# A change to a kernel

A Trainium2 kernel in Tile. Each change is traced through the code before it is run; then its result is given, and at the end why.

## The inputs

From the reference program:

~~~python
kernel_name = 'mk_gnn_resnorm_d1_gnn_768_125b85'
~~~

The reference program's inputs, by name, type and shape:

~~~text
x: float32 [10000, 768]
src: int32 [170000]
dst: int32 [170000]
L0_gnn_W1: float32 [768, 1024]
L0_gnn_a_src1: float32 [4, 256]
L0_gnn_a_dst1: float32 [4, 256]
L0_gnn_b1: float32 [1024]
L0_gnn_g1: float32 [1024]
L0_gnn_be1: float32 [1024]
L0_gnn_Wr1: float32 [768, 1024]
L0_gnn_br1: float32 [1024]
L0_gnn_W2: float32 [1024, 768]
L0_gnn_a_src2: float32 [1, 768]
L0_gnn_a_dst2: float32 [1, 768]
L0_gnn_b2: float32 [768]
L0_gnn_g2: float32 [768]
L0_gnn_be2: float32 [768]
L0_gnn_Wr2: float32 [1024, 768]
L0_gnn_br2: float32 [768]
~~~

## The kernel

This version passes the check below. Parts that the changes do not touch are left out, as marked.

~~~python
import itertools
import math
from contextlib import ExitStack, contextmanager
import concourse.bass as bass
import concourse.tile as tile
from concourse import mybir
from concourse._compat import with_exitstack
from concourse.bass import ds
from concourse.masks import make_identity
F32 = mybir.dt.float32
I32 = mybir.dt.int32
AF = mybir.ActivationFunctionType
OP = mybir.AluOpType
AX = mybir.AxisListType
P = 128
BANK = 512
BIG = 1.0e30
SLOPE = 0.2
EPS = 1e-5
NO_NODE = 1 << 20
DEGREES = 64
LISTS = 4
G = 4
RING1 = 28
RING2 = 40
LEAD = 3
ON_PE1 = 2
ON_PE = 3
def chunk_counts(n_edges):
    used = n_edges // P + 1
    return used, -(-used // P) * P + G
def slot_counts(n_nodes, n_edges):
    rate = max(n_edges / n_nodes - 1.0, 0.1)
    tails, term, below = [], math.exp(-rate), 0.0
    for k in range(DEGREES):
        below += term
        tails.append(max(n_nodes * (1.0 - below), 0.0))
        term *= rate / (k + 1)
    counts = []
    for t in range(-(-n_nodes // P)):
        room = t * P if t else 0.002
        k = next((k for k, m in enumerate(tails)
                  if m + 4.0 * math.sqrt(m * (1.0 - m / n_nodes)) * (t > 0) <= room), DEGREES - 3)
        counts.append(min(k + 1, DEGREES - 2))
    return counts
@with_exitstack
def gnn_kernel(ctx, tc, x, x_cols, src, dst, src_col, dst_col, W1, a_src1, a_dst1, b1, g1, be1, Wr1, br1,
# ... lines 48 to 52 left out
    C1, C2 = H1 * DH1, H2 * DH2
    R1, R2 = C1 + 2 * H1, C2 + 2 * H2
    NT = -(-N // P)
    NP = NT * P
    NCH = src_col.shape[1]
    NA = dst.shape[0] // (P * P)
    CAPS = slot_counts(N, n_edges)
    SLOTS = [c + 1 for c in CAPS]
    FIRST = [sum(SLOTS[:t]) for t in range(NT)]
    PSUM = bass.MemoryType.PSUM
    K0, K1 = D0 // P, C1 // P
    dram = ctx.enter_context(tc.tile_pool(name="dram", bufs=1, space=bass.MemoryType.DRAM))
    table1 = dram.tile([NP + 1, R1], F32, name="table1")
    table2 = dram.tile([NP + 1, R2], F32, name="table2")
    res2 = dram.tile([NP, C2], F32, name="res2")
    h1_d = dram.tile([NT, P, C1], F32, name="h1_d")
    shift = dram.tile([1, C2], F32, name="shift")
    order_d = [dram.tile([NP, 4], I32, name=f"order{i}_d") for i in range(LISTS)]
    consts = ctx.enter_context(tc.tile_pool(name="consts", bufs=1))
    ps_big = ctx.enter_context(tc.tile_pool(name="ps_big", bufs=2, space=PSUM))
    ps_tr = None
    @contextmanager
    def psum_for_transposes():
        nonlocal ps_tr
        with tc.tile_pool(name="ps_tr", bufs=2, space=PSUM) as ps_tr:
            yield
    ident = consts.tile([P, P], F32, name="ident")
    make_identity(nc, ident)
    node = consts.tile([P, P], F32, name="node")
    nc.gpsimd.iota(node, pattern=[[1, P]], base=0, channel_multiplier=0,
                   allow_small_or_imprecise_dtypes=True)
    eps = consts.tile([P, 1], F32, name="eps")
    nc.vector.memset(eps, EPS)
    slots = consts.tile([P, FIRST[-1] + SLOTS[-1]], I32, name="slots")
    order = consts.tile([P, NT], I32, name="order")
    fits = consts.tile([1, 1], I32, name="fits")
    lift = consts.tile([P, 1], F32, name="lift")
    def spread(pool, v, name):
        n = v.shape[-1] if len(v.shape) == 1 else v.shape[0] * v.shape[1]
        b = pool.tile([P, n], F32, name=name)
        nc.scalar.dma_start(b, bass.AP(tensor=v.tensor, offset=v.offset, ap=[[0, P], [1, n]]))
        return b
    def weights(pool, w, name, more=0):
        k, n = w.shape
        s = pool.tile([P, k // P, n + more], F32, name=name)
        nc.sync.dma_start(s[:, :, :n], w.rearrange("(k p) n -> p k n", p=P))
        return s
    def transposed(pool, a, n, name):
        k = n // P
        aT = pool.tile([P, k, P], F32, name=name)
        for j in range(0, k, BANK // P):
            m = min(BANK // P, k - j)
            p = ps_tr.tile([P, BANK // P, P], F32, name="tr")
            for i in range(m):
                nc.tensor.transpose(p[:, i, :], a[:, (j + i) * P:(j + i + 1) * P], ident)
            nc.scalar.copy(aT[:, j:j + m, :], p[:, :m, :])
        return aT
    def product(aT, w, n):
        k = w.shape[1]
        p = ps_big.tile([P, 2 * BANK], F32, name="big")
        for c in range(0, n, BANK):
            e = min(n, c + BANK)
            for j in range(k):
                nc.tensor.matmul(p[:, c:e], aT[:, j, :], w[:, j, c:e], start=(j == 0), stop=(j == k - 1))
        return p
    def inverse_deviation(pool, a, n):
        k = -(-n // BANK)
        st = pool.tile([P, k, 6], F32, name="st")
        for j in range(k):
            nc.vector.bn_stats(st[:, j, :], a[:, j * (n // k):(j + 1) * (n // k)])
        mv = pool.tile([P, 2], F32, name="mv")
        nc.vector.bn_aggr(mv, st.rearrange("p k s -> p (k s)"))
        sd = pool.tile([P, 1], F32, name="sd")
        nc.scalar.activation(sd, mv[:, 1:2], AF.Sqrt, bias=eps)
        nc.vector.reciprocal(sd, sd)
        return mv[:, 0:1], sd
    def leaky(to, a):
        nc.vector.scalar_tensor_tensor(to, a, SLOPE, a, op0=OP.mult, op1=OP.max)
    def prepare():
        with tc.tile_pool(name="prep", bufs=1, side="right") as pool, \
                tc.tile_pool(name="prep2", bufs=2, side="right") as pool2:
            rows = pool.tile([P, NA, P], I32, name="rows")
            nc.sync.dma_start(rows, bass.AP(tensor=dst.tensor, offset=0, ap=[[P, P], [P * P, NA], [1, P]]))
            nxt = pool.tile([P, NA, P], I32, name="nxt")
            nc.sync.dma_start(nxt, bass.AP(tensor=dst.tensor, offset=1, ap=[[P, P], [P * P, NA], [1, P]]))
            info = pool.tile([P, NT, 4], I32, name="info")
            nc.vector.memset(info, 0)
            for d in order_d:
                nc.sync.dma_start(d.rearrange("(p j) f -> p (j f)", p=P), info.rearrange("p j f -> p (j f)"))
            fall = pool2.tile([P, NA * P], F32, name="less", bufs=1).rearrange("p (a e) -> p a e", e=P)
            nc.vector.tensor_tensor(fall, rows, nxt, op=OP.subtract)
            wrong = pool.tile([P, 3], F32, name="wrong")
            nc.vector.reduce_max(wrong[:, 0:1], fall.rearrange("p a e -> p (a e)"), axis=AX.X)
            last = pool.tile([P, NA], F32, name="last")
            nc.vector.tensor_copy(last, rows[:, :, P - 1])
            most = pool.tile([P, NA, P], F32, name="most")
            for a in range(NA):
                p = ps_tr.tile([P, BANK // P, P], F32, name="tr")
                nc.tensor.transpose(p[:, 0, :], last[:, a:a + 1].to_broadcast([P, P]), ident)
                nc.vector.tensor_copy(most[:, a, :], p[:, 0, :])
            NB = NT + 1
            ids = pool.tile([P, NB], F32, name="ids")
            nc.gpsimd.iota(ids, pattern=[[1, NB]], base=0, channel_multiplier=NT,
                           allow_small_or_imprecise_dtypes=True)
            whole = pool.tile([P, NB], F32, name="whole")
            rest = pool.tile([P, NB], F32, name="rest")
            at = pool.tile([P, NB], I32, name="at")
            W, STEP = 8, 3
            yield
            def remainder(j, m, chunk):
                below = pool2.tile([P, STEP, P], F32, name="below", bufs=1)
                nc.vector.tensor_tensor(below[:, :m], chunk[:, :m],
                                        ids[:, j:j + m, None].to_broadcast([P, m, P]), op=OP.is_lt)
                nc.vector.reduce_sum(rest[:, j:j + m], below[:, :m], axis=AX.X)
            asked = []
            for j in range(0, NB, STEP):
                m = min(STEP, NB - j)
                for i in range(j, j + m):
                    less = pool2.tile([P, NA * P], F32, name="less", bufs=1)
# ... lines 172 to 174 left out
                chunk = pool2.tile([P, STEP, P], I32, name="chunk")
                for i in range(m):
                    nc.gpsimd.indirect_dma_start(
                        out=chunk[:, i, :], out_offset=None, in_=dst.rearrange("(c e) o -> c (e o)", e=P),
                        in_offset=bass.IndirectOffsetOnAxis(ap=at[:, j + i:j + i + 1], axis=0))
                for r in asked:
                    remainder(*r)
# ... lines 182 to 185 left out
            first = pool.tile([P, NB], F32, name="first")
            nc.vector.scalar_tensor_tensor(first, whole, float(P), rest, op0=OP.mult, op1=OP.add)
            count = pool.tile([P, NT], F32, name="count")
            nc.vector.tensor_sub(count, first[:, 1:], first[:, :NT])
            nc.vector.reduce_max(wrong[:, 1:2], count, axis=AX.X)
            nc.vector.tensor_scalar_add(wrong[:, 1:2], wrong[:, 1:2], float(2 - DEGREES))
            D = DEGREES
            real = pool.tile([P, NT], F32, name="real")
            nc.vector.tensor_scalar(real, ids[:, :NT], float(N), None, op0=OP.is_lt)
            key = pool.tile([P, NT], F32, name="key")
            nc.vector.scalar_tensor_tensor(key, count, 1.0, real, op0=OP.add, op1=OP.mult)
            nc.vector.tensor_scalar(key, key, 0.0, float(D - 1), op0=OP.max, op1=OP.min)
            hot = pool.tile([P, NT, D], F32, name="hot")
            nc.vector.tensor_tensor(hot, key[:, :, None].to_broadcast([P, NT, D]),
                                    node[:, None, :D].to_broadcast([P, NT, D]), op=OP.is_equal)
            before = pool.tile([P, NT + 1, D], F32, name="before")
# ... lines 202 to 206 left out
            ones = pool.tile([P, P], F32, name="ones")
            nc.vector.memset(ones, 1.0)
            number = pool.tile([P, 1], F32, name="number")
            nc.gpsimd.iota(number, pattern=[[0, 1]], base=0, channel_multiplier=1,
                           allow_small_or_imprecise_dtypes=True)
            lower = pool.tile([P, P], F32, name="lower")
            nc.vector.tensor_scalar(lower, node, number, None, op0=OP.is_gt)
            yield
            p = ps_tr.tile([P, BANK // P, P], F32, name="tr")
            nc.tensor.matmul(p[:, 0, :D], ones, before[:, NT, :], start=True, stop=True)
            each = pool.tile([P, D], F32, name="each")
# ... lines 218 to 220 left out
            while s < D:
                more = pool.tile([P, D], F32, name=f"more{s}")
# ... lines 223 to 226 left out
            rank = pool.tile([P, NT], F32, name="rank")
            for j in range(0, NT, W):
                m = min(W, NT - j)
                p = ps_tr.tile([P, BANK // P, P], F32, name="tr").rearrange("p a b -> p (a b)")
                nc.tensor.matmul(p[:, :m * D], lower, hot[:, j:j + m, :], start=True, stop=False)
                nc.tensor.matmul(p[:, :m * D], ones, before[:, j:j + m, :], start=False, stop=True)
                place = pool2.tile([P, W, D], F32, name="place", bufs=1)
                nc.vector.tensor_tensor(place[:, :m], p[:, :m * D].rearrange("p (m d) -> p m d", d=D),
                                        base[:, None, :].to_broadcast([P, m, D]), op=OP.add)
                nc.vector.tensor_mul(place[:, :m], place[:, :m], hot[:, j:j + m, :])
                nc.vector.reduce_sum(rank[:, j:j + m], place[:, :m], axis=AX.X)
                if j // W % 2:
                    yield
            to = pool.tile([P, NT], I32, name="to")
            nc.vector.tensor_copy(to, rank)
            facts = pool.tile([P, NT, 4], I32, name="facts")
# ... lines 243 to 245 left out
            for j in range(NT):
                nc.gpsimd.indirect_dma_start(
                    out=order_d[j % LISTS][:, :], out_offset=bass.IndirectOffsetOnAxis(ap=to[:, j:j + 1], axis=0),
                    in_=facts[:, j, :], in_offset=None)
                if j % 10 == 9:
# ... lines 251 to 253 left out
            sorted_ = pool.tile([P, NT, 4], I32, name="sorted_")
            others = [pool.tile([P, NT, 4], I32, name=n) for n in ("rows", "nxt", "info")]
# ... lines 256 to 260 left out
            for other in others:
                nc.vector.tensor_add(sorted_, sorted_, other)
            nc.vector.tensor_copy(order, sorted_[:, :, 0])
            begin = pool.tile([P, NT], I32, name="begin")
            nc.vector.tensor_copy(begin, sorted_[:, :, 1])
            filled = pool.tile([P, NT], F32, name="filled")
            nc.vector.tensor_copy(filled, sorted_[:, :, 2])
            room = pool.tile([P, NT], F32, name="room")
# ... lines 269 to 273 left out
            nc.vector.tensor_sub(room, filled, room)
            nc.vector.reduce_max(wrong[:, 2:3], room, axis=AX.X)
            worst = pool.tile([P, 1], F32, name="worst")
            nc.vector.reduce_max(worst, wrong, axis=AX.X)
            yield
            p = ps_tr.tile([P, BANK // P, P], F32, name="tr")
            nc.tensor.transpose(p[:, 0, :], worst.to_broadcast([P, P]), ident)
            nc.vector.reduce_max(wrong[:, 0:1], p[:, 0, :], axis=AX.X)
            nc.vector.tensor_scalar(fits, wrong[0:1, 0:1], 0.0, None, op0=OP.is_le)
            def listed(t, window):
                k = CAPS[t]
                have = pool2.tile([P, CAPS[0]], F32, name="have")
                nc.vector.tensor_scalar(have[:, :k], node[:, :k], filled[:, t:t + 1], None, op0=OP.is_lt)
                got = pool2.tile([P, CAPS[0]], F32, name="got")
                nc.vector.tensor_scalar(got[:, :k], window[:, :k], float(-NP), None, op0=OP.add)
                nc.vector.tensor_mul(got[:, :k], got[:, :k], have[:, :k])
                nc.vector.tensor_scalar_add(slots[:, FIRST[t] + 1:FIRST[t] + 1 + k], got[:, :k], float(NP))
                nc.vector.tensor_copy(slots[:, FIRST[t]:FIRST[t] + 1], order[:, t:t + 1])
            asked = []
            for t in range(NT):
                k = CAPS[t]
                window = pool2.tile([P, CAPS[0]], I32, name="window", bufs=10)
                nc.gpsimd.indirect_dma_start(
                    out=window[:, :k], out_offset=None, in_=src,
                    in_offset=bass.IndirectOffsetOnAxis(ap=begin[:, t:t + 1], axis=0))
                asked.append((t, window))
                if t % 4 == 3:
# ... lines 301 to 305 left out
            for r in asked:
                listed(*r)
    def gather(to, table, index, **more):
        nc.gpsimd.indirect_dma_start(out=to, out_offset=None, in_=table,
                                     in_offset=bass.IndirectOffsetOnAxis(ap=index, axis=0), **more)
    def divided(small, h_, acc, total, bias, heads, dh):
        inv = small.tile([P, heads], F32, name="inv")
        nc.vector.tensor_scalar(inv, total, 1e-16, None, op0=OP.add)
        nc.vector.reciprocal(inv, inv)
        for h in range(heads):
            s = slice(h * dh, (h + 1) * dh)
            if bias is None:
                nc.vector.tensor_scalar(h_[:, s], acc[:, s], inv[:, h:h + 1], None, op0=OP.mult)
            else:
                nc.vector.scalar_tensor_tensor(h_[:, s], acc[:, s], inv[:, h:h + 1], bias[:, s],
                                               op0=OP.mult, op1=OP.add)
    class Ring:
        def __init__(self, pool, table, row, size):
            self.table, self.size, self.issued = table, size, 0
            self.rows = pool.tile([P, size, row], F32, name="ring")
        def fetch(self, upto):
            for q in range(self.issued, min(upto, FIRST[-1] + SLOTS[-1])):
                gather(self.slot(q), self.table[:, :], slots[:, q:q + 1])
                self.issued = q + 1
        def slot(self, q):
            return self.rows[:, q % self.size, :]
        def parts(self, lo, hi):
            while lo < hi:
                r = lo % self.size
                m = min(hi - lo, self.size - r)
                yield lo, lo + m, self.rows[:, r:r + m, :]
                lo += m
    def logits(small, ring, lo, hi, ad, heads, c, top=None):
        n = hi - lo
        e = small.tile([P, ring.size, heads], F32, name="e")[:, :n]
        for a, b, rows in ring.parts(lo, hi):
            nc.vector.tensor_tensor(e[:, a - lo:b - lo], rows[:, :, c:c + heads],
                                    ad[:, None, :].to_broadcast([P, b - a, heads]), op=OP.add)
        leaky(e, e)
        new = small.tile([P, heads], F32, name="new")
        nc.vector.reduce_max(new, e.rearrange("p k h -> p h k"), axis=AX.X)
        if top is not None:
            nc.vector.tensor_max(new, new, top)
        nc.vector.tensor_tensor(e, e, new[:, None, :].to_broadcast([P, n, heads]), op=OP.subtract)
        nc.scalar.activation(e, e, AF.Exp)
        return e, new
    def normalised(small, e, heads):
        total = small.tile([P, heads], F32, name="total")
        nc.vector.reduce_sum(total, e.rearrange("p k h -> p h k"), axis=AX.X)
        nc.vector.tensor_scalar(total, total, 1e-16, None, op0=OP.add)
        nc.vector.reciprocal(total, total)
        nc.vector.tensor_mul(e, e, total[:, None, :].to_broadcast([P, e.shape[1], heads]))
    def weigh(acc, row, e, dh, first=None, shared=False):
        if shared:
            for h in range(e.shape[1]):
                s = slice(h * dh, (h + 1) * dh)
                nc.scalar.activation(row[:, s], row[:, s], AF.Copy, scale=e[:, h:h + 1])
            c = e.shape[1] * dh
            nc.vector.tensor_add(acc[:, :c], acc[:, :c], row[:, :c])
            return
        for h in range(e.shape[1]):
            s = slice(h * dh, (h + 1) * dh)
            nc.vector.scalar_tensor_tensor(acc[:, s], row[:, s], e[:, h:h + 1],
                                           (acc if first is None else first)[:, s], op0=OP.mult, op1=OP.add)
    def attend_parts(small, ring, acc, h_, ad, bias, heads, dh, t):
        c = heads * dh
        groups = -(-SLOTS[t] * 2 // ring.size)
        cuts = [FIRST[t] + SLOTS[t] * g // groups for g in range(groups + 1)]
        top = total = None
        nc.vector.memset(acc[:, :c], 0.0)
        for lo, hi in zip(cuts, cuts[1:]):
            e, new = logits(small, ring, lo, hi, ad, heads, c, top)
            part = small.tile([P, heads], F32, name="part")
            nc.vector.reduce_sum(part, e.rearrange("p k h -> p h k"), axis=AX.X)
            if top is not None:
                fade = small.tile([P, heads], F32, name="fade")
# ... lines 382 to 389 left out
            for q in range(lo, hi):
                weigh(acc, ring.slot(q), e[:, q - lo], dh, shared=heads > 1 and (q - lo) % 3)
                ring.fetch(q + 1 + ring.size)
        divided(small, h_, acc, total, bias, heads, dh)
    def deviation(small, a, n):
        k = -(-n // BANK)
        st = small.tile([P, k, 6], F32, name="st")
        for j in range(k):
            nc.vector.bn_stats(st[:, j, :], a[:, j * (n // k):(j + 1) * (n // k)])
        mv = small.tile([P, 2], F32, name="mv")
        nc.vector.bn_aggr(mv, st.rearrange("p k s -> p (k s)"))
        sd = small.tile([P, 1], F32, name="sd")
        nc.scalar.activation(sd, mv[:, 1:2], AF.Sqrt, bias=eps)
        return mv[:, 0:1], sd
    def scaled(to, a, n, mean_and_deviation, g, b):
        mean, inv = mean_and_deviation
        nc.vector.scalar_tensor_tensor(to, a[:, :n], mean, g, op0=OP.subtract, op1=OP.mult)
        nc.vector.reciprocal(inv, inv)
        nc.vector.scalar_tensor_tensor(to, to, inv, b, op0=OP.mult, op1=OP.add)
    def columns(to, a):
        p = ps_big.tile([P, 2 * BANK], F32, name="big").rearrange("p (k n) -> p k n", n=P)
        for i in range(to.shape[1]):
            nc.tensor.transpose(p[:, i, :], a[:, i * P:(i + 1) * P], ident)
        def move(j, e):
            return lambda: nc.scalar.copy(to[:, j:e, :], p[:, j:e, :])
        return [move(j, min(j + BANK // P, to.shape[1])) for j in range(0, to.shape[1], BANK // P)]
    def load(s, w):
        nc.sync.dma_start(s[:, :, :w.shape[1]], w.rearrange("(k p) n -> p k n", p=P))
    def spread_br1(pool, name):
        b = pool.tile([P, K1], F32, name="br1_c")
        with nc.allow_non_contiguous_dma(reason="1024 numbers"):
            nc.scalar.dma_start(b, br1.rearrange("(k p) -> p k", p=P))
        to = pool.tile([P, K1, P], F32, name=name)
        nc.vector.tensor_copy(to, b[:, :, None].to_broadcast([P, K1, P]))
        return to
    wp = ctx.enter_context(tc.tile_pool(name="wp", bufs=1, side="right"))
    w2, wr1 = (wp.tile([P, k, n], F32, name=s) for s, k, n in (("w2", K1, R2), ("wr1", K0, C1)))
    with tc.tile_pool(name="w1", bufs=1) as w1p, tc.tile_pool(name="l1", bufs=2) as io, \
            psum_for_transposes(), tc.manual_schedule():
        w1 = w1p.tile([P, K0, C1], F32, name="w1")
        xTs = {}
        def load_x(t):
            if t < NT:
                xTs[t] = io.tile([P, K0, P], F32, name="xT", bufs=3)
                nc.sync.dma_start(xTs[t], x_cols[t])
# ... lines 435 to 439 left out
        none = w1p.tile([P, R1], F32, name="none")[:1]
        nc.vector.memset(none[:, :C1], 0.0)
        nc.vector.memset(none[:, C1:], -BIG)
        nc.scalar.dma_start(table1[NP:NP + 1, :], none)
        nc.scalar.dma_start(table2[NP:NP + 1, :], none[:, C1 - C2:C1 + 2 * H2])
        b1_b = w1p.tile([P, R1], F32, name="none")[:, :C1]
        nc.scalar.dma_start(b1_b, bass.AP(tensor=b1.tensor, offset=b1.offset, ap=[[0, P], [1, C1]]))
        def weight_steps():
            brT = spread_br1(w1p, "brT")
            yield
            yield
            load(w2, W2)
            for i, a in enumerate((a_src2, a_dst2)):
                vec = spread(w1p, a, "a2")
                for k in range(K1):
                    yield
                    m = io.tile([P, C1], F32, name="scr")[:, :C2]
# ... lines 457 to 459 left out
            yield
            q = product(brT, w2, R2)
            row = io.tile([P, R1], F32, name="row")
            nc.scalar.copy(row[:, :R2], q[:, :R2])
# ... lines 464 to 466 left out
        for t in range(NT):
            p = product(xTs.pop(t), w1, C1)
            row = io.tile([P, R1], F32, name="row")
            nc.scalar.copy(row[:, :C1], p[:, :C1])
            for i, vec in enumerate((as_b, ad_b)):
                m = io.tile([P, C1], F32, name="scr")
# ... lines 473 to 477 left out
            nc.gpsimd.tensor_add(row[:, :C1], row[:, :C1], b1_b)
            load_x(t + 2)
            nc.sync.dma_start(table1[t * P:(t + 1) * P, :], row)
            next(steps, None)
        for _ in steps:
            pass
    def ordered_layer1():
        with tc.tile_pool(name="b1", bufs=1) as pool, tc.tile_pool(name="small1", bufs=2) as small, \
                tc.tile_pool(name="ps_acc1", bufs=2, space=PSUM) as ps_acc, tc.manual_schedule():
            ring = Ring(pool, table1, R1, RING1)
            ring.fetch(RING1)
            def fetch_x(t):
                xt = pool.tile([P, D0], F32, name="xt", bufs=2)
                gather(xt, x[:, :], order[:, t:t + 1])
                return xt
            xs = {t: fetch_x(t) for t in range(min(2, NT))}
            g1_b, be1_b = (spread(pool, v, n) for v, n in ((g1, "g1"), (be1, "be1")))
            def transposed_x(t):
                to = pool.tile([P, K0, P], F32, name="xT", bufs=2)
                return to, columns(to, xs[t])
            def weights_of(t):
                n = SLOTS[t]
                e, _ = logits(small, ring, FIRST[t], FIRST[t] + n, ring.slot(FIRST[t])[:, C1 + H1:], H1, C1)
                yield e
                normalised(small, e, H1)
                acc = ps_acc.tile([P, 2 * BANK], F32, name="acc")
                diagonals = pool.tile([P, ON_PE1 * H1, P], F32, name="diagonals")
# ... lines 505 to 507 left out
                for k in range(ON_PE1):
                    for i in range(H1):
                        c, d = i * DH1, (i + 1) * DH1
                        nc.tensor.matmul(acc[:, c:d], diagonals[:, k * H1 + i, :],
                                         ring.slot(FIRST[t] + k)[:, c:d],
                                         start=(k == 0 and c % BANK == 0),
                                         stop=(k == ON_PE1 - 1 and (d % BANK == 0 or d == C1)),
                                         skip_group_check=True)
                yield acc
            xT, moves = transposed_x(0)
            last = None
            ready = []
            for t in range(NT + 1):
                live, events = t < NT, []
                n = SLOTS[t] if live else 0
                whole = live and n <= ring.size
                if whole and not ready:
                    ready = list(weights_of(t))
                if last:
                    h, r, mean_rows = last
                    scaled(h, mean_rows, C1, deviation(small, mean_rows, C1), g1_b, be1_b)
                    nc.vector.scalar_tensor_tensor(h, h, 0.0, r[:, :C1], op0=OP.max, op1=OP.add)
                    hT = pool.tile([P, K1, P], F32, name="hT")
# ... lines 531 to 534 left out
                def dense():
                    nonlocal last, row, q
                    if last:
                        nc.sync.dma_start(h1_d[t - 1], hT.rearrange("p k n -> p (k n)"))
                        q = product(hT, w2, R2)
                        row = pool.tile([P, R2], F32, name="row")
                    last = [None, product(xT, wr1, C1), None] if live else None
                def next_x():
                    nonlocal xT, moves
                    if row is not None:
                        nc.scalar.copy(row, q[:, :R2])
                    if t + 1 < NT:
                        xT, moves = transposed_x(t + 1)
                events += [(ON_PE1 + 3, dense), (n * 3 // 4, next_x)]
                def due(k):
                    while events and events[0][0] <= k:
                        events.pop(0)[1]()
                if live:
                    h_ = pool.tile([P, C1], F32, name="h")
                    if whole:
                        e, acc = ready
                    else:
                        due(ON_PE1 + 3)
                        acc = ps_acc.tile([P, 2 * BANK], F32, name="acc")
                        ad = small.tile([P, H1], F32, name="ad")
                        nc.vector.tensor_copy(ad, ring.slot(FIRST[t])[:, C1 + H1:])
                        attend_parts(small, ring, acc, h_, ad, None, H1, DH1, t)
                    ready = []
                    ahead = iter(())
                    if whole and t + 1 < NT and SLOTS[t + 1] + LEAD <= ring.size:
                        ahead = weights_of(t + 1)
                    for k in range(n if whole else 0):
                        if k >= n - LEAD:
                            ready += itertools.islice(ahead, 1)
                        if k >= ON_PE1:
                            weigh(acc, ring.slot(FIRST[t] + k), e[:, k], DH1, shared=(k - ON_PE1) % 3)
                        ring.fetch(FIRST[t] + k + 1 + ring.size)
                        due(k)
                due(DEGREES)
                if row is not None:
                    nc.gpsimd.indirect_dma_start(
                        out=table2[:, :], out_offset=bass.IndirectOffsetOnAxis(ap=order[:, t - 1:t], axis=0),
                        in_=row, in_offset=None)
                if live:
                    last[0], last[2] = h_, acc if whole else h_
                    if t + 2 < NT:
                        xs[t + 2] = fetch_x(t + 2)
    def ordered_layer2():
        with tc.tile_pool(name="b2", bufs=1) as pool, tc.tile_pool(name="small2", bufs=2) as small, \
                tc.tile_pool(name="ps_acc2", bufs=2, space=PSUM) as ps_acc, tc.manual_schedule():
            ring = Ring(pool, table2, R2, RING2)
            ring.fetch(RING2)
            wr2, parts = w2[:, :, :C2], [wr1[:, k, :] for k in range(K0)]
            load(wr2, Wr2)
            b2_b, g2_b, be2_b = (spread(pool, v, n) for v, n in ((b2, "b2"), (g2, "g2"), (be2, "be2")))
            more = pool.tile([P, C2], F32, name="out")
            nc.scalar.dma_start(more, bass.AP(tensor=br2.tensor, offset=br2.offset, ap=[[0, P], [1, C2]]))
            nc.vector.tensor_add(be2_b, be2_b, more)
            more = pool.tile([P, C2], F32, name="out")
            nc.scalar.dma_start(more, shift.to_broadcast([P, C2]))
            nc.vector.tensor_add(b2_b, b2_b, more)
            q = product(spread_br1(pool, "brT"), wr2, C2)
            nc.vector.tensor_add(be2_b, be2_b, q[:, :C2])
            def fetch_x(t):
                hT, xt = parts[t % 2], parts[2 + t % 2][:, :D0]
                nc.sync.dma_start(hT, h1_d[t])
                gather(xt, x[:, :], order[:, t:t + 1])
                return hT.rearrange("p (k n) -> p k n", n=P), xt
            ones = pool.tile([1, P], F32, name="ones")
            nc.vector.memset(ones, 1.0)
            def weights_of(t):
                n = SLOTS[t]
                ad = small.tile([P, H2], F32, name="ad")
                nc.vector.tensor_add(ad, ring.slot(FIRST[t])[:, C2 + H2:], lift)
                e, _ = logits(small, ring, FIRST[t], FIRST[t] + n, ad, H2, C2)
                yield e
                normalised(small, e, H2)
                acc = ps_acc.tile([P, 2 * BANK], F32, name="acc")
                diagonals = pool.tile([P, ON_PE, P], F32, name="diagonals")
                for k in range(ON_PE):
                    nc.scalar.activation(diagonals[:, k, :], ident, AF.Copy, scale=e[:, k, :])
                for c in range(0, C2, BANK):
                    d = min(C2, c + BANK)
                    nc.tensor.matmul(acc[:, c:d], ones, b2_b[0:1, c:d], start=True, stop=False)
                for k in range(ON_PE):
                    for c in range(0, C2, BANK):
                        d = min(C2, c + BANK)
                        nc.tensor.matmul(acc[:, c:d], diagonals[:, k, :], ring.slot(FIRST[t] + k)[:, c:d],
                                         start=False, stop=(k == ON_PE - 1))
                yield acc
            def residual(t):
                hT, xt = fetch_x(t)
                r = ps_big.tile([P, 2 * BANK], F32, name="big")
                for c in range(0, C2, BANK):
                    d = min(C2, c + BANK)
                    nc.tensor.matmul(r[:, c:d], ident, xt[:, c:d], start=True, stop=False)
                    for j in range(K1):
                        nc.tensor.matmul(r[:, c:d], hT[:, j, :], wr2[:, j, c:d], start=False,
                                         stop=(j == K1 - 1))
                return r
            rs = {0: residual(0)}
            last = None
            ready = []
            for t in range(NT + 1):
                live = t < NT
                n = SLOTS[t] if live else 0
                whole = live and n <= ring.size
                if whole and not ready:
                    ready = list(weights_of(t))
                if last:
                    h, r, mean_rows = last
                    scaled(h, mean_rows, C2, deviation(small, mean_rows, C2), g2_b, be2_b)
                    nc.vector.tensor_add(h, h, r[:, :C2])
                    mean, inv = deviation(small, h, C2)
                    o = pool.tile([P, C2], F32, name="out")
                def finish():
                    nc.vector.reciprocal(inv, inv)
                    less = small.tile([P, 1], F32, name="less")
                    nc.vector.scalar_tensor_tensor(less, mean, -1.0, inv, op0=OP.mult, op1=OP.mult)
                    nc.scalar.activation(o, h, AF.Identity, bias=less, scale=inv)
                if live:
                    r = rs.pop(t)
                    h_ = parts[4 + t % 2][:, :C2]
                    if whole:
                        e, acc = ready
                    else:
                        assert not last
                        acc = ps_acc.tile([P, 2 * BANK], F32, name="acc")
                        ad = small.tile([P, H2], F32, name="ad")
                        nc.vector.tensor_add(ad, ring.slot(FIRST[t])[:, C2 + H2:], lift)
                        attend_parts(small, ring, acc, h_, ad, b2_b, H2, DH2, t)
                    ready = []
                    ahead = iter(())
                    if whole and t + 1 < NT and SLOTS[t + 1] + LEAD <= ring.size:
                        ahead = weights_of(t + 1)
                    for k in range(n if whole else 0):
                        if k >= n - LEAD:
                            ready += itertools.islice(ahead, 1)
                        if k >= ON_PE:
                            weigh(acc, ring.slot(FIRST[t] + k), e[:, k], DH2)
                        ring.fetch(FIRST[t] + k + 1 + ring.size)
                        if last and k == ON_PE + 1:
                            finish()
                        if t + 1 < NT and not k:
                            rs[t + 1] = residual(t + 1)
                    if t + 1 < NT and t + 1 not in rs:
                        rs[t + 1] = residual(t + 1)
                elif last:
                    finish()
                if last:
                    nc.gpsimd.indirect_dma_start(
                        out=out, out_offset=bass.IndirectOffsetOnAxis(ap=order[:, t - 1:t], axis=0),
                        in_=o, in_offset=None, bounds_check=N - 1, oob_is_err=False)
                last = (h_, r, acc if whole else h_) if live else None
    def general_path():
        def scaled_norm(small, a, n, g, b):
            mean, inv = inverse_deviation(small, a, n)
            nc.vector.scalar_tensor_tensor(a, a, mean, g, op0=OP.subtract, op1=OP.mult)
            nc.vector.scalar_tensor_tensor(a, a, inv, b, op0=OP.mult, op1=OP.add)
        def plain_norm(small, a, n):
            mean, inv = inverse_deviation(small, a, n)
            nc.vector.tensor_scalar(a, a, mean, inv, op0=OP.subtract, op1=OP.mult)
        def after_layer1(work, small, acc, total, xt, wr1, w2, wr2, vec):
            b1_b, g1_b, be1_b, br1_b = vec
            h = work.tile([P, C1], F32, name="h")
            r = product(transposed(work, xt, D0, "xT"), wr1, C1)
            rb = work.tile([P, C1], F32, name="rb")
            nc.vector.tensor_add(rb, r[:, :C1], br1_b)
# ... lines 703 to 705 left out
            hT = transposed(work, h, C1, "hT")
            q = product(hT, w2, R2)
            row = work.tile([P, R2], F32, name="row")
            nc.scalar.copy(row, q[:, :R2])
            q = product(hT, wr2, C2)
            nc.vector.tensor_add(xt, q[:, :C2], xt)
            return row, xt
        def after_layer2(keep, small, acc, total, r2, vec):
            b2_b, g2_b, be2_b = vec
            h = keep.tile([P, C2], F32, name="h")
            divided(small, h, acc, total, b2_b, H2, DH2)
            scaled_norm(small, h, C2, g2_b, be2_b)
            nc.vector.tensor_add(h, h, r2)
            plain_norm(small, h, C2)
            return h
        def layer2_vectors(pool):
            b2_b, g2_b, be2_b, br2_b = (spread(pool, v, n) for v, n in
                                        ((b2, "b2"), (g2, "g2"), (be2, "be2"), (br2, "br2")))
            nc.vector.tensor_add(be2_b, be2_b, br2_b)
            return b2_b, g2_b, be2_b
        def rows_of(t):
            return min(P, N - t * P)
        def find_bounds(bounds):
            with tc.tile_pool(name="find", bufs=1) as pool:
                rows = pool.tile([P, NA, P], I32, name="rows")
                nc.sync.dma_start(rows, bass.AP(tensor=dst.tensor, offset=0,
                                                ap=[[P, P], [P * P, NA], [1, P]]))
                ends = pool.tile([P, 2, NA], F32, name="ends")
                nc.vector.tensor_reduce(ends[:, 0], rows, axis=AX.X, op=OP.min)
                nc.vector.tensor_reduce(ends[:, 1], rows, axis=AX.X, op=OP.max)
                least, most = (pool.tile([P, NA, P], F32, name=n) for n in ("least", "most"))
                for i, to in enumerate((least, most)):
                    for a in range(NA):
                        p = ps_tr.tile([P, BANK // P, P], F32, name="tr")
                        nc.tensor.transpose(p[:, 0, :], ends[:, i, a:a + 1].to_broadcast([P, P]), ident)
                        nc.vector.tensor_copy(to[:, a, :], p[:, 0, :])
                span = pool.tile([P, 2], F32, name="span")
# ... lines 743 to 745 left out
                hit = pool.tile([P, NA * P], F32, name="hit")
# ... lines 747 to 750 left out
                at = pool.tile([P, NA * P], F32, name="at")
                got = pool.tile([P, 2], F32, name="got")
                for i, (step, base) in enumerate(((-1, NA * P), (1, 1))):
                    nc.gpsimd.iota(at, pattern=[[step, NA * P]], base=base, channel_multiplier=0,
                                   allow_small_or_imprecise_dtypes=True)
                    nc.vector.tensor_mul(at, at, hit)
                    nc.vector.reduce_max(got[:, i:i + 1], at, axis=AX.X)
                nc.vector.tensor_scalar(got[:, 0:1], got[:, 0:1], -1.0, float(NA * P), op0=OP.mult, op1=OP.add)
                nc.vector.tensor_tensor(got[:, 0:1], got[:, 0:1], got[:, 1:2], op=OP.min)
                nc.vector.tensor_copy(bounds, got)
        def attend_chunks(keep, work, small, lists, table, row, heads, dh, t):
# ... lines 762 to 764 left out
            acc = keep.tile([P, row], F32, name="gacc")
            nc.sync.dma_start(acc, table[t * P:(t + 1) * P, :])
            top = keep.tile([P, heads], F32, name="top")
            nc.vector.tensor_copy(top, acc[:, c:c + heads])
            total = keep.tile([P, heads], F32, name="total")
            nc.vector.memset(total, 1.0)
            adm = keep.tile([P, 2 * heads], F32, name="adm")
            nc.vector.tensor_copy(adm[:, :heads], acc[:, c + heads:])
            tmp = small.tile([P, heads], F32, name="tmp")
# ... lines 774 to 779 left out
            with tc.For_i(lo, hi, G) as i:
                idx = small.tile([P, G], I32, name="idx")
                nc.vector.tensor_copy(idx, srcs[:, ds(i, G)])
                own = small.tile([P, G], F32, name="own")
                nc.vector.tensor_scalar(own, dsts[:, ds(i, G)], float(-t * P), None, op0=OP.add)
                xg = work.tile([P, G, row], F32, name="gx")
                for g in range(G):
                    gather(xg[:, g, :], table[:, :], idx[:, g:g + 1])
                hot = work.tile([P, G, P], F32, name="ghot")
                nc.vector.tensor_tensor(hot, node[:, None, :].to_broadcast([P, G, P]),
                                        own[:, :, None].to_broadcast([P, G, P]), op=OP.is_equal)
                off = work.tile([P, G, P], F32, name="off")
                nc.gpsimd.tensor_scalar(off, hot, BIG, -BIG, op0=OP.mult, op1=OP.add)
                hotT = work.tile([P, G, P], F32, name="hotT")
                ph = ps_tr.tile([P, BANK // P, P], F32, name="tr")
# ... lines 795 to 797 left out
                tops = small.tile([P, G, heads], F32, name="tops")
                for g in range(0, G, zg):
                    z = work.tile([P, zg, heads, P], F32, name="z")
# ... lines 801 to 803 left out
                    pz = ps_tr.tile([P, BANK // P, P], F32, name="tr")
# ... lines 805 to 808 left out
                best = small.tile([P, heads], F32, name="best")
                nc.vector.reduce_max(best, tops.rearrange("p g h -> p h g"), axis=AX.X)
                nc.vector.tensor_max(top, top, best)
                tmp = small.tile([P, heads], F32, name="tmp")
                nc.vector.tensor_add(tmp, top, adm[:, :heads])
                new = small.tile([P, heads], F32, name="gnew")
                leaky(new, tmp)
                fade = small.tile([P, heads], F32, name="gfade")
# ... lines 817 to 819 left out
                sel = ps_tr.tile([P, BANK // P, P], F32, name="tr").rearrange("p a b -> p (a b)")
# ... lines 821 to 823 left out
                e = small.tile([P, G, heads], F32, name="ge")
# ... lines 825 to 829 left out
                tot = ps_tr.tile([P, BANK // P, P], F32, name="tr")[:, 0, :heads]
                agg = ps_big.tile([P, 2 * BANK], F32, name="big")
                for g in range(G):
                    nc.tensor.matmul(tot, hot[:, g, :], e[:, g, :], start=(g == 0), stop=(g == G - 1))
                for g in range(G):
                    wt = work.tile([P, heads, P], F32, name="wt")
# ... lines 836 to 851 left out
        with ExitStack() as s:
            s.enter_context(psum_for_transposes())
            lp = s.enter_context(tc.tile_pool(name="lists", bufs=1))
            srcs = lp.tile([P, NCH], I32, name="srcs")
            nc.sync.dma_start(srcs, src_col)
            dsts = lp.tile([P, NCH], I32, name="dsts")
            nc.scalar.dma_start(dsts, dst_col)
            bounds = lp.tile([P, 2], I32, name="bounds")
# ... lines 860 to 863 left out
            with tc.tile_pool(name="gkeep", bufs=1) as keep, tc.tile_pool(name="gwork", bufs=1) as work, \
                    tc.tile_pool(name="gsmall", bufs=1) as small:
                for t in range(NT):
                    xt = keep.tile([P, D0], F32, name="xt")
# ... lines 868 to 875 left out
            with tc.tile_pool(name="gv2", bufs=1) as vp, tc.tile_pool(name="gkeep2", bufs=1) as keep, \
                    tc.tile_pool(name="gwork2", bufs=1) as work, tc.tile_pool(name="gsmall2", bufs=1) as small:
                vec2 = layer2_vectors(vp)
                for t in range(NT):
                    r2 = keep.tile([P, C2], F32, name="r2")
# ... lines 881 to 892 left out
_FLOATS = ["W1", "a_src1", "a_dst1", "b1", "g1", "be1", "Wr1", "br1",
           "W2", "a_src2", "a_dst2", "b2", "g2", "be2", "Wr2", "br2"]
def kernel(**inputs):
# ... lines 896 to 902 left out
    def filled(a, n, value):
        b = np.full(n * P, value, a.dtype)
        b[:a.shape[0]] = a
        return b.reshape(n, P)
# ... lines 907 to 923 left out
    args = [nc.dram_tensor(k, a.shape, mybir.dt.from_np(a.dtype), kind="ExternalInput").ap()
            for k, a in arrays.items()]
    out = nc.dram_tensor("out_0_dram", shape, F32, kind="ExternalOutput").ap()
# ... lines 927 to 931 left out
~~~

## The check

Each version is built for the chip and then run in the instruction-level simulator with its race detector on. The run must end, and the outputs must be finite and agree with the reference within bounds. A version can fail by a data race, a semaphore race, a deadlock, NaN or inf, wrong values, a read of memory that it has not written, or a refusal by the build. The simulator fills memory that was never written with NaN and refuses most reads of bytes that still belong to an earlier tile. Tile gives a tile its slot at its first write; tiles of one tag take their slots in the order in which the code first writes them, while other ready work may be reordered; a deadlock over slots is found when the kernel is built.

## Change 1, to the kernel above

~~~diff
--- before.py
+++ after.py
@@ -58,7 +58,8 @@
     NA = dst.shape[0] // (P * P)
     CAPS = slot_counts(N, n_edges)
     SLOTS = [c + 1 for c in CAPS]
-    FIRST = [sum(SLOTS[:t]) for t in range(NT)]
+    FIRST = [sum(SLOTS[t + 1:]) for t in range(NT)]
+    TOTAL = FIRST[0] + SLOTS[0]
     PSUM = bass.MemoryType.PSUM
     K0, K1 = D0 // P, C1 // P
     dram = ctx.enter_context(tc.tile_pool(name="dram", bufs=1, space=bass.MemoryType.DRAM))
@@ -83,7 +84,7 @@
                    allow_small_or_imprecise_dtypes=True)
     eps = consts.tile([P, 1], F32, name="eps")
     nc.vector.memset(eps, EPS)
-    slots = consts.tile([P, FIRST[-1] + SLOTS[-1]], I32, name="slots")
+    slots = consts.tile([P, TOTAL], I32, name="slots")
     order = consts.tile([P, NT], I32, name="order")
     fits = consts.tile([1, 1], I32, name="fits")
     lift = consts.tile([P, 1], F32, name="lift")
@@ -324,7 +325,7 @@
             self.table, self.size, self.issued = table, size, 0
             self.rows = pool.tile([P, size, row], F32, name="ring")
         def fetch(self, upto):
-            for q in range(self.issued, min(upto, FIRST[-1] + SLOTS[-1])):
+            for q in range(self.issued, min(upto, TOTAL)):
                 gather(self.slot(q), self.table[:, :], slots[:, q:q + 1])
                 self.issued = q + 1
         def slot(self, q):
@@ -481,16 +482,20 @@
             next(steps, None)
         for _ in steps:
             pass
+    SLOTS, FIRST = SLOTS[::-1], FIRST[::-1]
+    def nodes(t):
+        return order[:, NT - 1 - t:NT - t]
     def ordered_layer1():
         with tc.tile_pool(name="b1", bufs=1) as pool, tc.tile_pool(name="small1", bufs=2) as small, \
                 tc.tile_pool(name="ps_acc1", bufs=2, space=PSUM) as ps_acc, tc.manual_schedule():
             ring = Ring(pool, table1, R1, RING1)
-            ring.fetch(RING1)
+            ring.fetch(SLOTS[0])
             def fetch_x(t):
                 xt = pool.tile([P, D0], F32, name="xt", bufs=2)
-                gather(xt, x[:, :], order[:, t:t + 1])
+                gather(xt, x[:, :], nodes(t))
                 return xt
             xs = {t: fetch_x(t) for t in range(min(2, NT))}
+            ring.fetch(RING1)
             g1_b, be1_b = (spread(pool, v, n) for v, n in ((g1, "g1"), (be1, "be1")))
             def transposed_x(t):
                 to = pool.tile([P, K0, P], F32, name="xT", bufs=2)
@@ -573,7 +578,7 @@
                 due(DEGREES)
                 if row is not None:
                     nc.gpsimd.indirect_dma_start(
-                        out=table2[:, :], out_offset=bass.IndirectOffsetOnAxis(ap=order[:, t - 1:t], axis=0),
+                        out=table2[:, :], out_offset=bass.IndirectOffsetOnAxis(ap=nodes(t - 1), axis=0),
                         in_=row, in_offset=None)
                 if live:
                     last[0], last[2] = h_, acc if whole else h_
@@ -583,22 +588,21 @@
         with tc.tile_pool(name="b2", bufs=1) as pool, tc.tile_pool(name="small2", bufs=2) as small, \
                 tc.tile_pool(name="ps_acc2", bufs=2, space=PSUM) as ps_acc, tc.manual_schedule():
             ring = Ring(pool, table2, R2, RING2)
-            ring.fetch(RING2)
+            ring.fetch(SLOTS[0])
             wr2, parts = w2[:, :, :C2], [wr1[:, k, :] for k in range(K0)]
             load(wr2, Wr2)
             b2_b, g2_b, be2_b = (spread(pool, v, n) for v, n in ((b2, "b2"), (g2, "g2"), (be2, "be2")))
             more = pool.tile([P, C2], F32, name="out")
             nc.scalar.dma_start(more, bass.AP(tensor=br2.tensor, offset=br2.offset, ap=[[0, P], [1, C2]]))
             nc.vector.tensor_add(be2_b, be2_b, more)
+            brT = spread_br1(pool, "brT")
             more = pool.tile([P, C2], F32, name="out")
             nc.scalar.dma_start(more, shift.to_broadcast([P, C2]))
             nc.vector.tensor_add(b2_b, b2_b, more)
-            q = product(spread_br1(pool, "brT"), wr2, C2)
-            nc.vector.tensor_add(be2_b, be2_b, q[:, :C2])
             def fetch_x(t):
                 hT, xt = parts[t % 2], parts[2 + t % 2][:, :D0]
                 nc.sync.dma_start(hT, h1_d[t])
-                gather(xt, x[:, :], order[:, t:t + 1])
+                gather(xt, x[:, :], nodes(t))
                 return hT.rearrange("p (k n) -> p k n", n=P), xt
             ones = pool.tile([1, P], F32, name="ones")
             nc.vector.memset(ones, 1.0)
@@ -633,8 +637,10 @@
                                          stop=(j == K1 - 1))
                 return r
             rs = {0: residual(0)}
+            ring.fetch(RING2)
             last = None
             ready = []
+            assert SLOTS[0] <= ring.size
             for t in range(NT + 1):
                 live = t < NT
                 n = SLOTS[t] if live else 0
@@ -658,7 +664,8 @@
                     if whole:
                         e, acc = ready
                     else:
-                        assert not last
+                        if last:
+                            finish()
                         acc = ps_acc.tile([P, 2 * BANK], F32, name="acc")
                         ad = small.tile([P, H2], F32, name="ad")
                         nc.vector.tensor_add(ad, ring.slot(FIRST[t])[:, C2 + H2:], lift)
@@ -675,6 +682,9 @@
                         ring.fetch(FIRST[t] + k + 1 + ring.size)
                         if last and k == ON_PE + 1:
                             finish()
+                        if not t and k == n - LEAD:
+                            q = product(brT, wr2, C2)
+                            nc.vector.tensor_add(be2_b, be2_b, q[:, :C2])
                         if t + 1 < NT and not k:
                             rs[t + 1] = residual(t + 1)
                     if t + 1 < NT and t + 1 not in rs:
@@ -683,7 +693,7 @@
                     finish()
                 if last:
                     nc.gpsimd.indirect_dma_start(
-                        out=out, out_offset=bass.IndirectOffsetOnAxis(ap=order[:, t - 1:t], axis=0),
+                        out=out, out_offset=bass.IndirectOffsetOnAxis(ap=nodes(t - 1), axis=0),
                         in_=o, in_offset=None, bounds_check=N - 1, oob_is_err=False)
                 last = (h_, r, acc if whole else h_) if live else None
     def general_path():
~~~

### Trace

1. The diff, in order.
- `FIRST` becomes suffix sums and `TOTAL` is added. `slots` keeps its width, `[P, TOTAL]`, and `fetch` clamps at `TOTAL`.
- After `for _ in steps`, `SLOTS` and `FIRST` are reversed and `nodes(t)` selects column `NT - 1 - t` of `order`.
- Layer 1: `ring.fetch(SLOTS[0])`, the two x gathers, then `ring.fetch(RING1)`. The x gather and the table2 scatter use `nodes`.
- Layer 2: the same split of ring fetches. `brT` is built early, and its `product` and add into `be2_b` leave the prologue. `fetch_x` uses `nodes`.
- Layer 2 loop: `assert SLOTS[0] <= ring.size`. The non-whole branch calls `finish()` if `last`. At `not t and k == n - LEAD`, `q = product(brT, wr2, C2)` (tag "big" of `ps_big`) is added to `be2_b`. The out scatter uses `nodes`.

2. Index arithmetic. With three tiles and SLOTS = [43, 28, 9], the new FIRST is [37, 9, 0] and TOTAL is 37 + 43 = 80, equal to the old width. `listed(t)` writes columns FIRST[t] to FIRST[t] + CAPS[t], so tile 2 fills 0..8, tile 1 fills 9..36 and tile 0 fills 37..79. Every column is covered once. After reversal SLOTS = [9, 28, 43] and FIRST = [0, 9, 37], which are again prefix sums. `nodes(0)` is column 2, the tile whose slots start at 0. The indices agree.

3. Do the closures see the right lists? `listed` needs the unreversed ones. `for _ in steps: pass` exhausts the steps at trace time before the reassignment, which sits in the body of `gnn_kernel`, so the layers see the new binding. `CAPS` is not reversed, and in the printed lines only the preparation uses it. This closes as far as those lines go.

4. Ring coverage, now that tiles grow. At `k = n - LEAD` of tile t the last fetch reached FIRST[t] + n - 3 + size = FIRST[t+1] - 3 + size. `weights_of(t + 1)` needs FIRST[t+1] + SLOTS[t+1], and the guard `SLOTS[t + 1] + LEAD <= ring.size` gives exactly that. Without the guard, `ready = list(weights_of(t))` runs once FIRST[t] + size rows are issued, enough for `n <= ring.size`. For t = 0, `ring.fetch(SLOTS[0])` has issued the rows, and the later fetch resumes at `self.issued`.

5. Layer 1 with a non-whole tile last. `due(ON_PE1 + 3)` runs `dense`, which replaces `last` by `[None, product(...), None]`. `acc` of the previous tile was consumed by `scaled` at the top of the iteration, so `ps_acc` has a slot. `h` has one slot: the previous h is written by `scaled` and the relu step before the new h is written by `divided`. Lines 531 to 534 are left out, so the transposes into `hT` rest on unseen lines. No printed line creates a fault here.

6. Layer 2 with a non-whole tile last. `finish()` writes `o` from `h` before `attend_parts`. The previous h is parts[4 + (NT-2) % 2] and the new one is parts[4 + (NT-1) % 2], which are different slices. The scatter follows `finish`. Fine; part of `attend_parts` is left out.

7. How small can SLOTS[0] be now? In the passing code the smallest tile came last with `last` set, and `finish()` ran for it only at `k == ON_PE + 1`, which is 4. Otherwise the scatter would have sent an unwritten `o`. Hence n is at least 5 for that tile, and `n - LEAD` is at least 2 at t = 0.

8. Is `be2_b` complete before its first reader? The reader is `scaled(..., g2_b, be2_b)` at the top of t = 1. The add is traced at t = 0, k = n - 3, and the assert makes tile 0 whole, so the loop does reach that k. The value is ordered correctly.

9. Does `q` have a PSUM slot there? `ps_big` is opened with `bufs=2`, and every user names its tile "big", `[P, 2 * BANK]` F32, 2 banks each. The tag therefore has two slots. By hand through layer 2:
- prologue: `rs = {0: residual(0)}` writes r0, first slot.
- t = 0, k = 0: `rs[t + 1] = residual(t + 1)` writes r1, second slot.
- t = 0, k = n - 3, at least 2: `product(brT, wr2, C2)` writes q, a third "big" tile.

10. Who has released r0 or r1 by then? r0 is popped by `r = rs.pop(t)` at t = 0, but that only moves the Python reference. It travels in `last = (h_, r, ...)`, and its sole read is `nc.vector.tensor_add(h, h, r[:, :C2])` at the top of t = 1. r1 is read at the top of t = 2. Neither read is traced before q. In the old prologue q was written and read before `residual(0)`, so at most two were live.

11. Could reordering free r0 first? The read of r0 takes `h`, which is produced by `scaled` with `be2_b`. `be2_b` is completed by `nc.vector.tensor_add(be2_b, be2_b, q[:, :C2])`, which reads q. The first matmul of q needs r0's slot. The chain is q's matmul → release of r0 → add of h and r0 → `scaled` → add into `be2_b` → q. Apart from the wait for the slot, these are data dependencies, so no engine order breaks the cycle while r0 and r1 hold both slots. First writes within a tag follow code order, so q cannot take the slot ahead of r1. Waiting on r1 instead is worse, because its read comes after r0's.

12. Could q take other PSUM? `ps_acc` is a separate pool with two 2-bank tiles. The two pools use 4 + 4 banks, all 8 that the Trainium skill's PSUM page gives per partition. There is no spare slot.

13. Remaining places. `brT` and `br1_c` were already tiles of this pool under the same names, so SBUF does not grow by them. `wr2` still holds Wr2 when q is computed. `more` under tag "out" is written and read in turn, and `o` comes only at t = 1.

14. Weighing. The reversal, ring bounds and non-whole tail hold up in the printed lines. The moved `product` asks for a third "big" tile while r0 and r1 are both live, on every schedule, and r0's release depends on that product's result. The forecast is a slot deadlock, found when the kernel is built, before any value is computed.

Verdict before the run: it deadlocks (chance of passing: 3 in 100).

### Result

The version deadlocked.

~~~text
DeadlockException: Deadlock detected!
Tile big_23589 (needed by I-23590, InstMatmult from kernel.py::117) is waiting for a slot of tag 'big' (without tag= or offset=, a tile's tag is its name) of pool 'ps_big' (bufs=2); all of that tag's slots are held by big_23393, big_23539.
If the tiles on a line above must be live at the same time, raise bufs= for their tag or give some of them another tag.
  line 937, in kernel: with tile.TileContext(nc) as tc:
~~~

## Trying a fix

Steps 9 to 11 found it: big_23589, wanted by I-23590 at kernel.py::117, is q, and big_23393 and big_23539 are r0 and r1. The product must precede `residual(1)`; its block already stands above that call, so only its k must become 0.

~~~diff
--- before.py
+++ after.py
@@ -683,5 +683,5 @@
                         if last and k == ON_PE + 1:
                             finish()
-                        if not t and k == n - LEAD:
+                        if not t and not k:
                             q = product(brT, wr2, C2)
                             nc.vector.tensor_add(be2_b, be2_b, q[:, :C2])
~~~

At t = 0, k = 0 only r0 is live, so q takes the second slot of "big". The add into `be2_b` reads q before `residual(1)` asks for a slot, and r1 can follow q without waiting for r0. The add still precedes `scaled` at t = 1, and no tile is added. The remaining risk is a fault the build never reached, most likely in the non-whole last tile or its left-out lines. Chance of passing: 87 in 100.

The patched version passed the check.

The run confirms that the product and its add fit before `residual(1)`; it was not made on a chip. The patch cures the fault. It gives up the place near the end of tile 0, but the product stays out of the prologue. "its k must become 0" is too strong: tracing `residual(1)` after the add would also keep `q` ahead of r1. The pass does not test each hunk alone.

## Why change 1 failed

The deciding rule is the message's: a tile waits while all slots of its tag are held, and tiles that must be live together need more slots. The two slots come from `bufs=2` in the code. Before the change, the prologue both wrote and read `q` ahead of `residual(0)`, so its slot never depended on a residual's release. Stopping at the build, the check reports a real cycle in the order that the code asks for.

On a chip. The build stops while the instructions are being ordered, so no program exists and nothing reaches a chip.

The trace in hindsight. The forecast was right, and steps 9 to 11 decided it. The chain of step 11, not the result, settles its question: reordering could not free r0 first.

One side remark is false. Step 3 says of `CAPS` that "in the printed lines only the preparation uses it"; `SLOTS = [c + 1 for c in CAPS]` uses it too, before the reversal, so the finding stands.

The sizes 43, 28 and 9 in step 2 are invented for the example. Step 5 rested on left-out transposes into `hT`, and step 6 on a partly left-out `attend_parts`. The patched version passed, so no second fault showed.

To carry over. When the write of a tile is moved later in a pipelined loop, count the tiles of its tag that are written but still to be read at the new place, and compare the count with `bufs`. If all slots are held there, check whether the read that would free one depends on the moved tile's own result, or stands behind work that needs that tile in an engine order fixed by `manual_schedule`.
